# A change to a kernel

A Trainium2 kernel in raw Bass. Each change is traced through the code before it is run; then its result is given, and at the end why.

## The inputs

From the reference program:

~~~python
kernel_name = 'mk_sandwich_d1_jaxref_r4_4d6cee'
~~~

The reference program's inputs, by name, type and shape:

~~~text
L0_attn_x: float32 [8, 512, 256]
L0_attn_norm_w: float32 [256]
L0_attn_norm_b: float32 [256]
L0_attn_in_w: float32 [1024, 256]
L0_attn_in_b: float32 [1024]
L0_attn_conv_w: float32 [512, 1, 4]
L0_attn_conv_b: float32 [512]
L0_attn_xproj_w: float32 [33, 512]
L0_attn_A_log: float32 [16]
L0_attn_D: float32 [512]
L0_attn_out_w: float32 [256, 512]
L0_attn_out_b: float32 [256]
L0_ffn_n1_w: float32 [256]
L0_ffn_n2_w: float32 [256]
L0_ffn_wq: float32 [256, 256]
L0_ffn_wk: float32 [256, 256]
L0_ffn_wv: float32 [256, 256]
L0_ffn_wo: float32 [256, 256]
L0_ffn_qn_w: float32 [16]
L0_ffn_kn_w: float32 [16]
L0_ffn_gate_w: float32 [4, 256]
L0_ffn_e0_up: float32 [512, 256]
L0_ffn_e0_down: float32 [256, 512]
L0_ffn_e1_w1: float32 [512, 256]
L0_ffn_e1_w2: float32 [512, 256]
L0_ffn_e1_down: float32 [256, 512]
L0_ffn_e2_l1: float32 [512, 256]
L0_ffn_e2_l2: float32 [512, 512]
L0_ffn_e2_l3: float32 [512, 512]
L0_ffn_e2_l4: float32 [256, 512]
L0_ffn_e3_down: float32 [256, 256]
L0_ffn_e3_up: float32 [512, 256]
L0_ffn_e3_out: float32 [256, 512]
~~~

## The kernel

This version passes the check below. Parts that the changes do not touch are left out, as marked.

~~~python
from contextlib import ExitStack
import concourse.bass as bass
from concourse import mybir
F32 = mybir.dt.float32
F32R = mybir.dt.float32r
BF16 = mybir.dt.bfloat16
U32 = mybir.dt.uint32
I32 = mybir.dt.int32
ACT = mybir.ActivationFunctionType
ALU = mybir.AluOpType
AX = mybir.AxisListType
P = 128
EPS_LN = 1e-5
EPS_RMS = 1.1920929e-07
MASKED = -1e30
class Links:
    def __init__(self, eng, sem, per):
        self.eng, self.sem, self.per, self.base, self.k = eng, sem, per, 0, 0
    def batch(self, b):
        assert self.k in (0, self.per), (self.k, self.per)
        self.base, self.k = b * self.per, 0
    def __call__(self, ins):
        self.k += 1
        ins.then_inc(self.sem, 1)
        self.eng.wait_ge(self.sem, self.base + self.k)
# ... lines 26 to 69 left out
def alone(eng, passed):
    eng.sem_inc(passed, 1)
# ... lines 72 to 75 left out
def mixer_attention_experts(nc, d, scratch, out):
    B, T, D = d["x"].shape
    NT = T // P
# ... lines 79 to 81 left out
    HD = 16
# ... lines 83 to 86 left out
    ZM = 64
# ... lines 88 to 95 left out
    with ExitStack() as ctx:
        def sem(name):
            return ctx.enter_context(nc.semaphore(name))
# ... lines 99 to 101 left out
        with ExitStack() as first:
            def sb(name, shape, dt=F32):
                return first.enter_context(nc.sbuf_tensor(name, shape, dt))
# ... lines 105 to 118 left out
            for name, n in (("norm_w", KC), ("norm_b", KC), ("in_b", 2 * IC), ("conv_w", 4 * IC),
                            ("conv_b", IC), ("D", IC), ("n1_w", KC), ("qn_w", 1), ("kn_w", 1)):
                at[name] = vecs[:, col:col + n]
                col += n
            b_in = sb("b_in", [P, 2 * IC])
            d2 = sb("d2", [P, IC])
            out_b = sb("out_b", [P, D])
            x = sb("x_sb", [P, NT, D])
            u = sb("u", [P, NT, D])
            z = sb("z", [P, NT, D])
            zT_h, zT_l = sb("zT_h", [P, KC, T], F32R), sb("zT_l", [P, KC, T], F32R)
            xi = sb("xi", [P, IC, T + 3])
            xc = sb("xc", [P, IC, T])
# ... lines 132 to 142 stand in the diff
            ms, rqk, nt = (sb(n, [P, NT * 2 * H]) for n in ("ms", "rqk", "nt"))
            qkT = sb("qkT", [P, 2, 2, T], F32R)
            v2 = sb("v2", [P, NT, D])
            v = sb("v", [P, NT, H, 32])
            qS, kS = sb("qS", [P, SLOTS, 2, T], F32R), sb("kS", [P, SLOTS, 2, T], F32R)
            mxs = sb("mxs", [P, 2, 8])
            nm = sb("nm", [P, 2, 16], F32R)
            nmT = sb("nmT", [16, 2, P], F32R)
            pt = sb("pt", [P, PTS, T])
            oTs = sb("oTs", [P, T])
            rc = sb("rc", [P, NT, 4])
            otok = sb("otok", [P, NT, D])
            oT = sb("oT", [P, KC, T])
            w_stage = pt[:, 0:8, :].rearrange("p s t -> p (s t)")
            win_f = w_stage[:, 0:KC * 2 * DI].rearrange("p (k n) -> p k n", k=KC)
# ... lines 158 to 168 stand in the diff
            def in_order(table):
                return [f"{name}{i}" for slot in range(NPAIR * UNITS) for name in table for i in due(table, name, slot)]
            f_order, o_order = in_order(FRONT), in_order(ODD)
            fb = Banks(banks[0:3], [sem(f"front_full{i}") for i in range(3)],
                       [sem(f"front_moved{i}") for i in range(3)], f_order)
            ob = Banks(banks[3:4], [sem("o_full")], [sem("o_moved")], o_order)
            mx_bank, st_bank = banks[4:6], banks[6:8]
            mx_full, mx_read = sem("mx_full"), sem("mx_read")
            st_full, exp_done = sem("st_full"), sem("exp_done")
            w_loaded, consts, w_hi, bias_mm, w_ready = (
                sem(n) for n in ("w_loaded", "consts", "w_hi", "bias_mm", "w_ready"))
            x_loaded, x1_stored, xin_stored = sem("x_loaded"), sem("x1_stored"), sem("xin_stored")
# ... lines 181 to 186 stand in the diff
            v_placed = sem("v_placed")
            stacked = [sem(f"stacked{i}") for i in range(SLOTS)]
            nm_ready = sem("nm_ready")
            rows = [sem("rows0"), sem("rows1")]
            o_sums, res_loaded, xr_stored = sem("o_sums"), sem("res_loaded"), sem("xr_stored")
            dve_mix, dve_qk, dve_pre = sem("dve_mix"), sem("dve_qk"), sem("dve_pre")
            pool_mix, pool_pre = sem("pool_mix"), sem("pool_pre")
            pool_x, pool_u, dve_x = sem("pool_x"), sem("pool_u"), sem("dve_x")
            passed = sem("passed")
            def units(descending):
                w = (lambda i: (i + 1) * P) if descending else (lambda j: (NT - j) * P)
                full, three, two, one = (3, 2, 1, 0) if descending else (0, 1, 2, 3)
                res = []
# ... lines 200 to 225 left out
            def has_next(b):
                return not isinstance(b, int) or b < B - 1
            def is_first(b):
                return isinstance(b, int) and b == 0
            with nc.Block() as block:
                @block.sync
                def _(sp):
                    for dst, src in ((win_f, d["in_w"]), (wqkv_f, d["wqkv"]), (wout[:], d["out_w"]),
                                     (wo[:], d["wo"]), (wc, d["xproj_w"][:, :, 1 + HD:1 + 2 * HD]),
                                     (vecs[:], d["vecs"]), (out_b[:], d["out_b"])):
                        sp.dma_start(dst, src).then_inc(w_loaded, 16)
                    def store_qk(t, b):
                        for c in range(4):
                            fb.wait_moved(sp, t, f"qt{c}")
                            alone(sp, passed)
                            for part in range(2):
                                if c < 2:
                                    dst = q_dram[one(b), :, part, :, c, :].rearrange("b r d t -> (b r) d t")
                                else:
                                    dst = k_dram[one(b), :, :, part, c - 2, :].rearrange("b r d t -> (b r) d t")
                                sp.dma_start(dst, qkT[:, c % 2, part, :].bitcast(F32)).then_inc(qk_out[c % 2], 16)
                    def stack(b, pair):
                        s = pair % SLOTS
                        if pair == 0:
                            sp.wait_ge(qk_out[0], 64 * b + 64)
                            sp.wait_ge(qk_out[1], 64 * b + 64)
                            alone(sp, passed)
                        if pair >= SLOTS or not is_first(b):
                            sp.wait_ge(st_full, b * PU + (pair - SLOTS + 1) * UNITS)
                            alone(sp, passed)
# ... lines 256 to 263 left out
                    def load_residual(t, b):
                        ob.wait_full(sp, t, "t-1")
                        alone(sp, passed)
                        sp.wait_ge(xin_stored, 16 * (b + 1))
                        alone(sp, passed)
                        sp.dma_start(otok[:], of_batch(xr_dram, b)).then_inc(res_loaded, 16)
                    def store_xr(t, b):
                        ob.wait_moved(sp, t, "wo-1")
                        alone(sp, passed)
# ... lines 273 to 291 left out
                def _(pool):
                    nc.gpsimd.memset(ident[:], 0.0)
                    nc.gpsimd.memset(mask_q[:], 0.0)
                    nc.gpsimd.memset(mask_k[:], 0.0)
                    nc.gpsimd.memset(minus_half[:], -0.5)
                    nc.gpsimd.memset(v[:], 1.0)
                    nc.gpsimd.memset(xi[:], 0.0).then_inc(pool_pre, 1)
                    pool.wait_ge(pool_pre, 1)
                    nc.gpsimd.affine_select(out=ident[:], in_=ident[:], compare_op=ALU.not_equal, fill=1.0,
                                            base=0, pattern=[[-1, P]], channel_multiplier=1)
                    nc.gpsimd.affine_select(out=mask_q[:], in_=mask_q[:], compare_op=ALU.is_ge, fill=MASKED,
                                            base=0, pattern=[[-1, P]], channel_multiplier=1)
                    nc.gpsimd.affine_select(out=mask_k[:], in_=mask_k[:], compare_op=ALU.is_ge, fill=MASKED,
# ... lines 305 to 314 stand in the diff
                        link(tt(t, var, r0, ALU.mult))
                        link(tt(e, t, r0, ALU.mult))
# ... lines 317 to 323 stand in the diff
                                      op0=ALU.subtract, op1=ALU.mult)
                        return last
                    def load_x(b):
                        if not is_first(b):
                            pool.wait_ge(x1_ready, b)
                            alone(pool, passed)
                        pool.dma_start(x[:], of_batch(x_dram, b)).then_inc(x_loaded, 16)
# ... lines 331 to 339 stand in the diff
                        ulink(normed(u, x, mv, 0))
                        for i in range(NT):
                            last = tt(u[:, i, :], u[:, i, :], out_b[:], ALU.add)
                        last.then_inc(ub_ready, 1)
                    def place_v(t, b, tail):
                        fb.wait_moved(pool, t - 1, "v3")
                        fb.wait_moved(pool, t - 1, "v2")
                        fb.wait_moved(pool, t - 1, "v1")
                        if tail is not None:
                            ob.wait_full(pool, t, "pv-0")
                        alone(pool, passed)
                        for i in range(NT):
                            last = nc.gpsimd.tensor_copy(v[:, i, :, 0:HD], v2[:, i, :].rearrange("p (h d) -> p h d", d=HD))
                        last.then_inc(v_placed, 1)
                    def turn(t, tail, att, nxt, qkv, mix):
                        if is_first(mix):
                            load_x(mix)
                            xlink.batch(mix)
                            scales_of_x(mix)
                        if mix is not None:
                            make_u(mix)
                        if att is not None:
                            place_v(t, att, tail)
                        if mix is not None:
                            b = mix
                            link.batch(b)
                            pool.wait_ge(silu_done, b + 1)
                            for c in range(IC):
                                last = tt(sz[:, c, :], sz[:, c, :], xc[:, c, :], ALU.mult)
                            last.then_inc(p_ready, 1)
# ... lines 370 to 381 stand in the diff
                            normed(xin, u, mv1, 3).then_inc(xin_ready, 1)
                            pool.dma_start(of_batch(x1_dram, b), u[:]).then_inc(x1_stored, 16)
                            pool.wait_ge(xin_ready, b + 1)
                            alone(pool, passed)
                            pool.dma_start(of_batch(xr_dram, b), xin).then_inc(xin_stored, 16)
                    all_turns(pool, turn)
                    pool.wait_ge(x1_stored, 16 * B)
                    pool.wait_ge(xin_stored, 16 * B)
                @block.scalar
                def _(act):
                    activation, copy = nc.scalar.activation, ACT.Copy
                    for s in fb.moved + ob.moved:
                        act.sem_inc(s, 1)
                    act.sem_inc(exp_done, 2)
                    act.wait_ge(w_loaded, 16 * 7)
                    activation(win_h[:], win_f, copy)
                    activation(wqkv_h[:], wqkv_f, copy).then_inc(w_hi, 1)
                    act.wait_ge(w_ready, 1)
# ... lines 400 to 405 stand in the diff
                        fb.now_moved(activation(dst, bank[:], ACT.Identity, bias=b_in[:, m:m + 1]), f"in{m}")
                    def silus(t, b):
                        act.wait_ge(conv_done, b + 1)
                        for m in range(3):
                            fb.wait_moved(act, t, f"in{2 * IC - 1 - m}")
                        activation(sz[:], sz[:], ACT.Silu)
                        activation(xc[:], xc[:], ACT.Silu).then_inc(silu_done, 1)
                    def gate(t):
                        bank = fb.wait_full(act, t, "gate0")
                        fb.now_moved(activation(th[:], bank[:], ACT.Tanh, scale=0.5), "gate0")
                    def raw_and_squares(t, b, i):
                        bank = fb.wait_full(act, t, f"qk{i}")
# ... lines 418 to 420 left out
                    def qk_transposed(t, b, c):
                        if c >= 2 or not is_first(b):
                            act.wait_ge(qk_out[c % 2], b * 64 + (c // 2) * 32)
                        move_hi(t, f"qt{c}", qkT[:, c % 2, 0, :], at["qn_w"] if c < 2 else at["kn_w"], qk_hi)
                    def values(t, b, i):
                        bank = fb.wait_full(act, t, f"v{i}")
                        if i == 0 and not is_first(b):
                            act.wait_ge(v_placed, b)
                        fb.now_moved(activation(v2[:, i, :], bank[:, 0:D], copy), f"v{i}")
                    def minus_max(t, b, pair, slot_pair):
                        bank = ob.wait_full(act, t, f"mt{slot_pair - 1}")
                        if pair >= 2 or not is_first(b):
                            act.wait_ge(rows[pair % 2], b * (NPAIR * 8) + (pair // 2) * 16)
                        ob.now_moved(activation(nmT[:, pair % 2, :], bank[0:16, 0:P], copy), f"mt{slot_pair - 1}")
                    def exps(b, pair, n):
                        k = pair * UNITS + n
                        act.wait_ge(st_full, b * PU + k + 1)
                        activation(pt[:, k % PTS, :], st_bank[k % 2][:], ACT.Exp).then_inc(exp_done, 1)
                    def o_move(t, use, dst):
# ... lines 440 to 445 stand in the diff
                                exps(att, p, n)
                            if tail is not None:
                                if due(ODD, "pv-", slot):
                                    o_move(t, "pv-0", oTs[:])
                                for c in due(ODD, "t-", slot):
                                    o_move(t, f"t-{c}", oT[:, c, :])
                            if att is not None:
                                for g in due(ODD, "pv", slot):
                                    o_move(t, f"pv{g}", oTs[:])
                            if n == MT and of_pair(att, nxt, p + 1) is not None:
                                minus_max(t, *of_pair(att, nxt, p + 1), p + 1)
                            if mix is not None:
                                for c in due(FRONT, "zt", slot):
                                    move_hi(t, f"zt{c}", zT_h[:, c, :], at["norm_w"][:, c:c + 1], z_hi)
                                for m in due(FRONT, "in", slot):
                                    in_proj(t, m)
                            if qkv is not None:
                                for c in due(FRONT, "ht", slot):
# ... lines 464 to 469 stand in the diff
                                for i in due(FRONT, "qk", slot):
                                    raw_and_squares(t, qkv, i)
                            if qkv is not None:
                                for i in due(FRONT, "v", slot):
                                    values(t, qkv, i)
                                for c in due(FRONT, "qt", slot):
                                    qk_transposed(t, qkv, c)
# ... lines 477 to 483 stand in the diff
                    dve.sem_inc(sq_summed, 2)
                    nc.vector.memset(qS[:].bitcast(F32), 0.0)
                    nc.vector.memset(kS[0:SR].bitcast(F32), 0.0)
                    nc.vector.memset(kS[SR:P].bitcast(F32), 1.0)
                    dve.wait_ge(w_loaded, 16 * 7)
                    ts(wout[:], wout[:], 0.5, None, op0=ALU.mult)
                    ts(d2[:], at["D"], 2.0, 1.0, op0=ALU.mult, op1=ALU.add)
                    ts(at["qn_w"], at["qn_w"], float(HD) ** -0.5, None, op0=ALU.mult)
                    nc.vector.tensor_reduce(gate_col[:], wc, AX.X, ALU.add).then_inc(dve_pre, 1)
                    dve.wait_ge(dve_pre, 1)
                    for c in range(IC):
                        ts(wgate[:, c, :], gate_col[:, c:c + 1].to_broadcast([P, P]), 1.0 / HD, None, op0=ALU.mult)
                    dve.wait_ge(w_hi, 1)
                    tt(win_l[:], win_f, win_h[:].bitcast(F32), ALU.subtract)
# ... lines 498 to 523 stand in the diff
                        fb.now_moved(stt(dst, bank[:], w, hi.bitcast(F32), ALU.mult, ALU.subtract), use)
                    def conv(t, b, step):
                        if step == 0 and not is_first(b):
                            dve.wait_ge(xin_stored, 16 * b)
                        j = step % 4
                        for m in range(2 * (step // 4), 2 * (step // 4) + 2):
                            w = at["conv_w"][:, 4 * m + j:4 * m + j + 1]
                            if j == 0:
                                fb.wait_moved(dve, t, f"in{m}")
                                last = ts(xc[:, m, :], xi[:, m, 0:T], w, at["conv_b"][:, m:m + 1], op0=ALU.mult, op1=ALU.add)
                            else:
                                last = stt(xc[:, m, :], xi[:, m, j:j + T], w, xc[:, m, :], ALU.mult, ALU.add)
                        if step < 7:
                            link(last)
                        else:
                            last.then_inc(conv_done, 1)
                    def y(t, b):
                        fb.wait_moved(dve, t, "gate0")
                        dve.wait_ge(p_ready, b + 1)
                        for c in range(IC):
                            last = stt(sz[:, c, :], th[:], d2[:, c:c + 1], sz[:, c, :], ALU.add, ALU.mult)
                        last.then_inc(y_ready, 1)
                    def mixer_out(t, b, k):
                        dve.wait_ge(ub_ready, b + 1)
                        bank = fb.wait_full(dve, t, f"out{k}")
                        fb.now_moved(tt(z[:, 2 * k:2 * k + 2, :], bank[:].rearrange("p (i d) -> p i d", d=D),
                                        u[:, 2 * k:2 * k + 2, :], ALU.add), f"out{k}")
# ... lines 551 to 570 stand in the diff
                                                AX.X, ALU.add).then_inc(sq_summed, 1)
                    def guess_rsqrt(b):
                        dve.wait_ge(sq_summed, b * NT + NT + 2)
                        qlink(ts(ms[:], ms[:], 1.0 / HD, EPS_RMS, op0=ALU.mult, op1=ALU.add))
                        qlink(ts(rqk[:].bitcast(I32), ms[:].bitcast(I32), -0.5, float(0x5f3759df), op0=ALU.mult, op1=ALU.add))
                    def newton(b, step):
                        qlink(tt(nt[:], rqk[:], rqk[:], ALU.mult))
                        qlink(stt(nt[:], nt[:], -0.5, ms[:], ALU.mult, ALU.mult))
                        qlink(stt(rqk[:], nt[:], 1.5, rqk[:], ALU.add, ALU.mult))
                    def scale_qk():
                        for i in range(NT):
                            a = qk_raw[:, i, :].rearrange("p (h d) -> p h d", d=HD)
                            last = tt(a, a, rqk[:, i * 2 * H:(i + 1) * 2 * H].unsqueeze(2).to_broadcast([P, 2 * H, HD]), ALU.mult)
# ... lines 584 to 595 left out
                    def minus_max(b, pair):
                        k, m = b * NPAIR + pair, mxs[:, pair % 2, :]
                        dve.wait_ge(mx_read, b * PU + (pair + 1) * UNITS + 2)
                        ts(nm[:, pair % 2, 0:8], m, -1.0, None, op0=ALU.mult).then_inc(nm_ready, 1)
                        dve.wait_ge(nm_ready, 2 * k + 1)
                        stt(nm[:, pair % 2, 8:16], m, -1.0, nm[:, pair % 2, 0:8].bitcast(F32),
                            ALU.mult, ALU.subtract).then_inc(nm_ready, 1)
                    def o_norm(t, b, g, use):
                        bank = ob.wait_full(dve, t, use)[:].rearrange("p (i q e) -> p i q e", q=4, e=32)
                        if g == 0 and not is_first(b):
# ... lines 606 to 608 left out
                        for e in range(2):
                            pair = 2 * g + e
                            dst = otok[:].rearrange("p i (h f) -> p i h f", h=2)[:, :, :, HD * pair:HD * (pair + 1)]
                            last = tt(dst, bank[:, :, 2 * e:2 * e + 2, 0:HD],
                                      rc[:, :, 2 * e:2 * e + 2].unsqueeze(3).to_broadcast([P, NT, 2, HD]), ALU.mult)
                        ob.now_moved(last, use)
                    def wo_add(t, b, k):
                        bank = ob.wait_full(dve, t, f"wo-{k}")
                        dve.wait_ge(res_loaded, 16 * (b + 1))
                        dst = otok[:, 2 * k:2 * k + 2, ZM:]
                        ob.now_moved(tt(dst, bank[:, 0:2 * DO].rearrange("p (i d) -> p i d", d=DO), dst, ALU.add), f"wo-{k}")
                    def turn(t, tail, att, nxt, qkv, mix):
                        if mix is not None:
# ... lines 622 to 628 stand in the diff
                            p, n = slot // UNITS, slot % UNITS
                            if of_pair(att, nxt, p + 2) is not None:
                                maxima(*of_pair(att, nxt, p + 2), n)
                                if n == 4:
                                    minus_max(*of_pair(att, nxt, p + 2))
                            if tail is not None:
                                if due(ODD, "ot-", slot):
                                    o_norm(t, tail, 3, "ot-0")
                                for k in due(ODD, "wo-", slot):
                                    wo_add(t, tail, k)
                            if att is not None:
                                for g in due(ODD, "ot", slot):
                                    o_norm(t, att, g, f"ot{g}")
                            if mix is not None:
                                if slot == Y:
# ... lines 644 to 651 stand in the diff
                            if qkv is not None:
                                for c in due(FRONT, "ht", slot):
                                    move_lo(t, f"ht{c}", zT_l[:, c, :], zT_h[:, c, :], at["n1_w"][:, c:c + 1],
                                            h_hi, qkv * KC + c + 1)
                                for i in due(FRONT, "qk", slot - 1):
                                    sum_squares(t, i)
                                if slot == GUESS:
                                    guess_rsqrt(qkv)
                                for k in range(3):
                                    if slot == (GUESS, *NEWTON)[k]:
                                        newton(qkv, k)
                                if slot == SCALE:
                                    scale_qk()
                                for c in due(FRONT, "qt", slot):
                                    w = at["qn_w"] if c < 2 else at["kn_w"]
                                    move_lo(t, f"qt{c}", qkT[:, c % 2, 1, :], qkT[:, c % 2, 0, :], w, qk_hi, qkv * 4 + c + 1)
                            if mix is not None:
                                step = slot - FRONT["in"][1] - 1
                                if 0 <= step < 8:
                                    conv(t, mix, step)
                                for k in due(FRONT, "out", slot - 1):
# ... lines 673 to 686 stand in the diff
                    mm = nc.tensor.matmul
                    def split(out_ap, stat, mov):
                        for c in range(KC):
                            (sh, sl), (mh, ml) = stat(c), mov(c)
                            for s, m in ((sh, mh), (sh, ml), (sl, mh)):
                                last = mm(out_ap, s, m, start=(c == 0 and s is sh and m is mh), stop=(c == KC - 1 and s is sl))
                        return last
                    def transposes(bank, sources):
                        for i, src in enumerate(sources):
                            last = nc.tensor.transpose(bank[:, i * P:(i + 1) * P], src, ident[:])
                        return last
                    pe.wait_ge(w_loaded, 16 * 7)
# ... lines 699 to 705 left out
                    def z_transposes(t, b, c, src, name, ready):
# ... lines 707 to 709 left out
                        fb.now_full(transposes(bank, [src[:, i, c * P:(c + 1) * P] for i in range(NT)]), f"{name}{c}")
                    def in_proj(t, m):
                        if m == 0:
                            for c in range(KC):
                                fb.wait_moved(pe, t, f"zt{c}")
# ... lines 715 to 718 left out
                    def gate(t, b):
# ... lines 720 to 739 left out
                    def qk(t, i):
                        if i == 0:
                            for c in range(KC):
                                fb.wait_moved(pe, t, f"ht{c}")
# ... lines 744 to 804 left out
                    def turn(t, tail, att, nxt, qkv, mix):
                        fb.start(pe, t)
                        ob.start(pe, t)
                        for slot in range(PU):
# ... lines 809 to 829 left out
                            if mix is not None:
                                for c in due(FRONT, "zt", slot):
                                    z_transposes(t, mix, c, z, "zt", z_ready)
                                for m in due(FRONT, "in", slot):
                                    in_proj(t, m)
                            if qkv is not None:
                                for c in due(FRONT, "ht", slot):
                                    z_transposes(t, qkv, c, hz, "ht", hz_ready)
                            if mix is not None and due(FRONT, "gate", slot):
                                gate(t, mix)
                            if qkv is not None:
                                for i in due(FRONT, "qk", slot):
                                    qk(t, i)
                                for i in due(FRONT, "v", slot):
                                    qkv_product(t, f"v{i}", i, slice(2 * D, 3 * D))
                                for c in due(FRONT, "qt", slot):
                                    qk_transposes(t, qkv, c)
                            if mix is not None:
                                for i in range(2):
                                    for k in due(FRONT, "out", slot - i):
# ... lines 850 to 854 left out
def experts(nc, ctx, d, banks, x1_dram, xr_dram, out_dram):
    B, _, NT, D = out_dram.shape
# ... lines 857 to 860 left out
    ZM = D - DO
    E = 4
    LARGEST = 3.4028234663852886e38
    def sb(name, shape, dt=F32):
        return ctx.enter_context(nc.sbuf_tensor(name, shape, dt))
    def sem(name):
        return ctx.enter_context(nc.semaphore(name))
# ... lines 868 to 894 left out
    st6, mvf = sb("st6_f", [P, NT, 6]), sb("mv_f", [P, NT, 2])
# ... lines 896 to 907 left out
    UB = Banks(banks[0:4], [sem(f"up_full{i}") for i in range(4)], [sem(f"up_moved{i}") for i in range(4)],
               2 + len(up_units))
    DB = Banks(banks[4:7], [sem(f"down_full{i}") for i in range(3)], [sem(f"down_moved{i}") for i in range(3)], 9)
    down_order = [0, 1, 3, 2]
    D_USE = {(e, k): 1 + 2 * n + k for n, e in enumerate(down_order) for k in range(2)}
    w_in = [sem(f"w_in{i}") for i in range(len(UPS))]
    w2_loaded, consts2, w_hi2, w_lo2 = sem("w2_loaded"), sem("consts2"), sem("w_hi2"), sem("w_lo2")
    x_in = [sem("x_in0"), sem("x_in1")]
    sq_in, rms_scale, xz_ready, xf_hi = sem("sq_in"), sem("rms_scale"), sem("xz_ready"), sem("xf_hi")
    exact_ready, lo_ready = sem("exact_ready"), sem("lo_ready")
    shifted, ex_ready = sem("shifted"), sem("ex_ready")
    f_stats, f_scale, out_ready = sem("f_stats"), sem("f_scale"), sem("out_ready")
    stored = [sem("stored0"), sem("stored1")]
    dve2, pool_e1, pool_ef = sem("dve2"), sem("pool_e1"), sem("pool_ef")
    passed2 = sem("passed2")
# ... lines 923 to 929 left out
    with nc.Block() as block:
        @block.sync
        def _(sp):
            for n, s in zip(UPS, w_in):
                sp.dma_start(stage[n], d[n]).then_inc(s, 16)
            for dst, src in [(down[n][:], d[n]) for n in DOWNS] + [(gate_w[:], d["gate_w"]), (n2_w[:], d["n2_w"])]:
                sp.dma_start(dst, src).then_inc(w2_loaded, 16)
# ... lines 937 to 941 left out
            with sp.Fori(0, B // 2 - 1) as k:
                for par in range(2):
                    b = 2 * k + par
                    sp.wait_ge(out_ready, b + 1)
                    alone(sp, passed2)
                    sp.dma_start(of_batch(out_dram, b), x1[:, par, :, :]).then_inc(stored[par], 16)
                    sp.wait_ge(stored[par], 16 * k + 16)
                    alone(sp, passed2)
# ... lines 950 to 958 left out
        def _(pool):
# ... lines 960 to 965 left out
            tt, ts = nc.gpsimd.tensor_tensor, nc.gpsimd.tensor_scalar
            def head(b):
                pool.wait_ge(sq_in, b + 1)
                alone(pool, passed2)
                ts(e1[:], ssx[:], 1.0 / D, EPS_RMS, op0=ALU.mult, op1=ALU.add).then_inc(pool_e1, 1)
                pool.wait_ge(pool_e1, b + 1)
                tt(r2[:], e1[:], minus_half[:], ALU.pow).then_inc(rms_scale, 1)
            def turn(b, nxt, par):
# ... lines 974 to 976 left out
                alone(pool, passed2)
                ts(ef[:], mvf[:, :, 1], EPS_LN, None, op0=ALU.add).then_inc(pool_ef, 1)
                pool.wait_ge(pool_ef, b + 1)
                tt(rf[:], ef[:], minus_half[:], ALU.pow).then_inc(f_scale, 1)
# ... lines 981 to 983 left out
        def _(act):
# ... lines 985 to 992 left out
            def move_xf_hi(b):
                for c in range(KC):
                    t = UB.wait_full(act, b, c)
                    activation(xf[0][:, c, :], t[:], copy, scale=n2_w[:, c:c + 1]).then_inc(xf_hi, 1)
# ... lines 997 to 1032 left out
        def _(dve):
            tt, ts, stt = nc.vector.tensor_tensor, nc.vector.tensor_scalar, nc.vector.scalar_tensor_tensor
            reduce = nc.vector.tensor_reduce
            link = Links(dve, dve2, 16)
            dve.sem_inc(lo_ready, 2)
            def head(b, par):
                dve.wait_ge(rms_scale, b + 1)
                wait_loaded(dve, b, par)
                for i in range(NT):
                    last = ts(xz[:, i, :], xr[:, par, i, :], r2[:, i:i + 1], None, op0=ALU.mult)
                last.then_inc(xz_ready, 1)
            def move_xf_lo(b):
                for c in range(KC):
                    t = UB.wait_full(dve, b, c)
                    dve.wait_ge(xf_hi, b * KC + c + 1)
                    UB.now_moved(stt(xf[1][:, c, :], t[:], n2_w[:, c:c + 1], xf[0][:, c, :].bitcast(F32),
                                     ALU.mult, ALU.subtract), c)
            def wide(a):
                return a.unsqueeze(2).to_broadcast([P, NT, E])
            def logits(b):
# ... lines 1053 to 1057 left out
                link(tt(finite[:], raw[:], raw[:], ALU.is_equal))
                alone(dve, passed2)
                link(nc.vector.copy_predicated(lg[:], finite[:], raw[:]))
                link(ts(lg[:], lg[:], LARGEST, -LARGEST, op0=ALU.min, op1=ALU.max))
                link(reduce(m1[:], lg[:], AX.X, ALU.max))
                tt(dl[:], lg[:], wide(m1[:]), ALU.subtract).then_inc(shifted, 1)
            def choose(b):
                dve.wait_ge(ex_ready, b + 1)
                link(reduce(s1[:], ex[:], AX.X, ALU.add))
                link(nc.vector.reciprocal(i1[:], s1[:]))
                link(tt(pr[:], ex[:], wide(i1[:]), ALU.mult))
                for e in range(E):
                    if e > 0:
                        last = tt(beats[:, :, e, 0:e], pr[:, :, 0:e], pr[:, :, e:e + 1].to_broadcast([P, NT, e]), ALU.is_ge)
                    if e < E - 1:
                        last = tt(beats[:, :, e, e + 1:], pr[:, :, e + 1:], pr[:, :, e:e + 1].to_broadcast([P, NT, E - 1 - e]), ALU.is_gt)
                link(last)
                link(reduce(rank[:], beats[:], AX.X, ALU.add))
                link(stt(wts[:], rank[:], 2.0, pr[:], ALU.is_lt, ALU.mult))
                link(reduce(s2[:], wts[:], AX.X, ALU.add))
                link(ts(s2[:], s2[:], 1e-8, None, op0=ALU.add))
                link(nc.vector.reciprocal(i2[:], s2[:]))
                link(tt(wts[:], wts[:], wide(i2[:]), ALU.mult))
            def up(b, n, count):
                name, m, _, kind = up_units[n]
                if kind == "split":
# ... lines 1084 to 1087 left out
                    tt(split_into[name][1][:, m, :], exact[:, k % 2, :], split_into[name][0][:, m, :].bitcast(F32),
                       ALU.subtract).then_inc(lo_ready, 1)
                elif kind == "times":
                    t = UB.wait_full(dve, b, 2 + n)
                    UB.wait_moved(dve, b, 1 + n)
                    UB.now_moved(tt(hid[1][:, m, :], t[:], gates[:, m % 2, :], ALU.mult), 2 + n)
            def combine(b, par):
                for n, e in enumerate(down_order):
                    for k in range(2):
# ... lines 1097 to 1099 left out
                        for i in range(2):
                            acc = xr[:, par, 2 * k + i, ZM:]
                            last = stt(acc, t[:, i * DO:(i + 1) * DO], wts[:, 2 * k + i, e:e + 1], acc, ALU.mult, ALU.add)
                        DB.now_moved(last, D_USE[e, k])
            def last_norm(b, par):
                for k in range(2):
                    DB.wait_moved(dve, b, D_USE[down_order[-1], k])
                for i in range(NT):
                    last = nc.vector.bn_stats(st6[:, i, :], xr[:, par, i, :])
                link(last)
                alone(dve, passed2)
                for i in range(NT):
                    last = nc.vector.bn_aggr(mvf[:, i, :], st6[:, i, :])
                last.then_inc(f_stats, 1)
                dve.wait_ge(f_scale, b + 1)
                for i in range(NT):
                    last = ts(xr[:, par, i, :], xr[:, par, i, :], mvf[:, i, 0:1], rf[:, i:i + 1], op0=ALU.subtract, op1=ALU.mult)
                link(last)
                tt(x1[:, par, :, :], x1[:, par, :, :], xr[:, par, :, :], ALU.add).then_inc(out_ready, 1)
            def turn(b, nxt, par):
                link.batch(b)
# ... lines 1121 to 1134 left out
            for n, name in enumerate(UPS):
                dve.wait_ge(w_hi2, n + 1)
                tt(up_l[name][:], stage[name], up_h[name][:].bitcast(F32), ALU.subtract).then_inc(w_lo2, 1)
# ... lines 1138 to 1141 left out
        def _(pe):
# ... lines 1143 to 1150 left out
            def gate(b):
# ... lines 1152 to 1187 left out
            def turn(b, nxt, par):
                gate(b)
# ... lines 1190 to 1240 left out
~~~

## The check

Each version is built for the chip and then run in the instruction-level simulator with its race detector on. The run must end, and the outputs must be finite and agree with the reference within bounds. A version can fail by a data race, a semaphore race, a deadlock, NaN or inf, wrong values, a read of memory that it has not written, or a refusal by the build. The simulator fills memory that was never written with NaN and refuses most reads of bytes that still belong to an earlier tile.

## Change 1, to the kernel above

~~~diff
--- before.py
+++ after.py
@@ -132,11 +132,11 @@
             xin = xc[:, 0:2, :].rearrange("p c t -> p (c t)").rearrange("p (i d) -> p i d", d=D)
             sz = sb("sz", [P, IC, T])
             th = sb("th", [P, T])
-            st6 = sb("st6", [P, NT, 6])
+            st6 = sb("st6", [P, 3, NT, 6])
             mv = sb("mv", [P, NT, 2])
             mv1 = sb("mv1", [P, NT, 2])
             mvf = sb("mvf", [P, NT, 2])
-            sm = sb("sm", [P, 8, NT])
+            sm = sb("sm", [P, 11, NT])
             hz = sb("hz", [P, NT, D])
             qk_raw = sb("qk_raw", [P, NT, 2 * D])
             sq = sb("sq", [P, 2, T])
@@ -158,11 +158,11 @@
             wqkv_f = w_stage[:, KC * 2 * DI:KC * 2 * DI + KC * 3 * D].rearrange("p (k n) -> p k n", k=KC)
             wc = pt[:, 8:8 + IC * HD // T + 1, :].rearrange("p s t -> p (s t)")[:, 0:IC * HD].rearrange("p (c d) -> p c d", c=IC)
             MT = 1
-            FRONT = {"zt": [0, 0], "in": [3, 4, 5, 6, 7, 8, 9, 10], "ht": [12, 12], "gate": [15],
+            FRONT = {"zt": [0, 0], "in": [2, 3, 4, 5, 6, 7, 8, 9], "ht": [12, 12], "gate": [15],
                      "qk": [14, 14, 14, 16], "v": [27, 28, 29, 30], "qt": [22, 22, 24, 25], "out": [18, 20]}
             ODD = {"pv-": [2], "ot-": [4], "t-": [7, 9], "wo-": [12, 17], "pv": [14, 24, 34], "ot": [22, 27, 38],
                    "mt": [UNITS * p + MT for p in range(NPAIR)]}
-            SILU, Y, STATS_OUT, X1, HZ, STATS, NORM = 13, 16, 23, 26, 33, 34, 37
+            SILU, Y, STATS_OUT, X1, HZ, STATS, NORM = 13, 16, 23, 25, 32, 33, 37
             GUESS, NEWTON, SCALE = 17, (18, 18), 19
             def due(table, name, slot):
                 return [i for i, s in enumerate(table[name]) if s == slot]
@@ -181,6 +181,7 @@
             stats, scales, z_ready, z_hi = sem("stats"), sem("scales"), sem("z_ready"), sem("z_hi")
             conv_done, silu_done, p_ready, y_ready = (
                 sem(n) for n in ("conv_done", "silu_done", "p_ready", "y_ready"))
+            out_normed = sem("out_normed")
             ub_ready, x1_ready, xin_ready, hz_ready = sem("ub_ready"), sem("x1_ready"), sem("xin_ready"), sem("hz_ready")
             h_hi, sq_summed, qk_normed, qk_hi = sem("h_hi"), sem("sq_summed"), sem("qk_normed"), sem("qk_hi")
             qk_out = [sem("qk_out0"), sem("qk_out1")]
@@ -305,10 +306,14 @@
                                             base=0, pattern=[[1, P]], channel_multiplier=-1).then_inc(pool_pre, 1)
                     pool.wait_ge(pool_pre, 2)
                     nc.gpsimd.tensor_copy(ident16[:], ident[:]).then_inc(consts, 1)
-                    link, xlink, ulink = Links(pool, pool_mix, 7), Links(pool, pool_x, 6), Links(pool, pool_u, 1)
+                    link, xlink, ulink = Links(pool, pool_mix, 11), Links(pool, pool_x, 8), Links(pool, pool_u, 1)
                     tt, ts = nc.gpsimd.tensor_tensor, nc.gpsimd.tensor_scalar
                     half = minus_half
-                    def two_norms(link, m_v, r0, rs, eps_out):
+                    def shift(link, m_v, r, minus_mr):
+                        link(tt(sm[:, 7, :], m_v[:, :, 0], r, ALU.mult))
+                        alone(pool, passed)
+                        ts(minus_mr, sm[:, 7, :], -1.0, None, op0=ALU.mult).then_inc(scales, 1)
+                    def two_norms(link, m_v, r0, rs, minus_mr, eps_out):
                         var, e, t = m_v[:, :, 1], sm[:, 6, :], sm[:, 7, :]
                         link(ts(e, var, EPS_LN, None, op0=ALU.add))
                         link(tt(r0, e, half[:, 0:NT], ALU.pow))
@@ -317,7 +322,8 @@
                         alone(pool, passed)
                         link(ts(t, e, eps_out, None, op0=ALU.add))
                         link(tt(e, t, half[:, 0:NT], ALU.pow))
-                        tt(rs, e, r0, ALU.mult).then_inc(scales, 1)
+                        link(tt(rs, e, r0, ALU.mult))
+                        shift(link, m_v, rs, minus_mr)
                     def normed(dst, src, m_v, scale):
                         for i in range(NT):
                             last = ts(dst[:, i, :], src[:, i, :], m_v[:, i, 0:1], sm[:, scale, i:i + 1],
@@ -331,9 +337,10 @@
                     def scales_of_x(b):
                         pool.wait_ge(stats, b * 3 + 1)
                         alone(pool, passed)
-                        two_norms(xlink, mv, sm[:, 0, :], sm[:, 1, :], EPS_LN)
+                        two_norms(xlink, mv, sm[:, 0, :], sm[:, 1, :], sm[:, 8, :], EPS_LN)
                     def make_u(b):
                         if not is_first(b):
+                            pool.wait_ge(hz_ready, b)
                             pool.wait_ge(x1_stored, 16 * b)
                             alone(pool, passed)
                         ulink.batch(b)
@@ -370,12 +377,13 @@
                             pool.wait_ge(stats, b * 3 + 2)
                             alone(pool, passed)
                             link(ts(sm[:, 6, :], mvf[:, :, 1], EPS_LN, None, op0=ALU.add))
-                            tt(sm[:, 2, :], sm[:, 6, :], half[:, 0:NT], ALU.pow).then_inc(scales, 1)
+                            link(tt(sm[:, 2, :], sm[:, 6, :], half[:, 0:NT], ALU.pow))
+                            shift(link, mvf, sm[:, 2, :], sm[:, 9, :])
                             if has_next(b):
                                 load_x(b + 1)
                             pool.wait_ge(stats, b * 3 + 3)
                             alone(pool, passed)
-                            two_norms(link, mv1, sm[:, 3, :], sm[:, 4, :], EPS_RMS)
+                            two_norms(link, mv1, sm[:, 3, :], sm[:, 4, :], sm[:, 10, :], EPS_RMS)
                             if has_next(b):
                                 xlink.batch(b + 1)
                                 scales_of_x(b + 1)
@@ -400,6 +408,20 @@
                     def move_hi(t, use, dst, w, ready):
                         bank = fb.wait_full(act, t, use)
                         activation(dst, bank[:], copy, scale=w).then_inc(ready, 1)
+                    def normed(b, which, dst, src, r, minus_mr):
+                        act.wait_ge(scales, b * 3 + which + 1)
+                        for i in range(NT):
+                            last = activation(dst[:, i, :], src[:, i, :], ACT.Identity, scale=sm[:, r, i:i + 1],
+                                              bias=sm[:, minus_mr, i:i + 1])
+                        return last
+                    def make_z(b):
+                        if not is_first(b):
+                            act.wait_ge(x1_ready, b)
+                        normed(b, 0, z, x, 1, 8).then_inc(z_ready, 1)
+                    def norm_out(b):
+                        normed(b, 1, z, z, 2, 9).then_inc(out_normed, 1)
+                    def make_h(b):
+                        normed(b, 2, hz, u, 4, 10).then_inc(hz_ready, 1)
                     def in_proj(t, m):
                         bank = fb.wait_full(act, t, f"in{m}")
                         dst = xi[:, m, 3:] if m < IC else sz[:, m - IC, :]
@@ -440,6 +462,8 @@
                         bank = ob.wait_full(act, t, use)
                         ob.now_moved(activation(dst, bank[:], copy), use)
                     def turn(t, tail, att, nxt, qkv, mix):
+                        if is_first(mix):
+                            make_z(mix)
                         for slot in range(PU):
                             p, n = slot // UNITS, slot % UNITS
                             if att is not None:
@@ -464,6 +488,12 @@
                                     move_hi(t, f"ht{c}", zT_h[:, c, :], at["n1_w"][:, c:c + 1], h_hi)
                             if mix is not None and slot == SILU:
                                 silus(t, mix)
+                            if mix is not None and slot == X1:
+                                norm_out(mix)
+                            if mix is not None and slot == HZ:
+                                make_h(mix)
+                            if mix is not None and slot == NORM and has_next(mix):
+                                make_z(mix + 1)
                             if mix is not None and due(FRONT, "gate", slot):
                                 gate(t)
                             if qkv is not None:
@@ -477,7 +507,7 @@
                     all_turns(act, turn)
                 @block.vector
                 def _(dve):
-                    link, qlink = Links(dve, dve_mix, 2 + 7 + 1), Links(dve, dve_qk, 11)
+                    link, qlink = Links(dve, dve_mix, 2 + 7), Links(dve, dve_qk, 11)
                     xlink = Links(dve, dve_x, 1)
                     tt, ts, stt = nc.vector.tensor_tensor, nc.vector.tensor_scalar, nc.vector.scalar_tensor_tensor
                     dve.sem_inc(mx_read, 2)
@@ -498,26 +528,18 @@
                     tt(wqkv_l[:], wqkv_f, wqkv_h[:].bitcast(F32), ALU.subtract)
                     dve.wait_ge(bias_mm, 1)
                     tt(b_in[:], mx_bank[0][:, 0:2 * IC], at["in_b"], ALU.add).then_inc(w_ready, 1)
-                    def normed(dst, src, m_v, scale):
+                    def row_stats(link, src, m_v, which):
                         for i in range(NT):
-                            last = ts(dst[:, i, :], src[:, i, :], m_v[:, i, 0:1], sm[:, scale, i:i + 1],
-                                      op0=ALU.subtract, op1=ALU.mult)
-                        return last
-                    def row_stats(link, src, m_v):
-                        for i in range(NT):
-                            last = nc.vector.bn_stats(st6[:, i, :], src[:, i, :])
+                            last = nc.vector.bn_stats(st6[:, which, i, :], src[:, i, :])
                         link(last)
                         alone(dve, passed)
                         for i in range(NT):
-                            last = nc.vector.bn_aggr(m_v[:, i, :], st6[:, i, :])
+                            last = nc.vector.bn_aggr(m_v[:, i, :], st6[:, which, i, :])
                         last.then_inc(stats, 1)
                     def norm_in(b):
                         dve.wait_ge(x_loaded, 16 * (b + 1))
                         xlink.batch(b)
-                        row_stats(xlink, x, mv)
-                    def make_z(b):
-                        dve.wait_ge(scales, b * 3 + 1)
-                        normed(z, x, mv, 1).then_inc(z_ready, 1)
+                        row_stats(xlink, x, mv, 0)
                     def move_lo(t, use, dst, hi, w, ready, count):
                         bank = fb.wait_full(dve, t, use)
                         dve.wait_ge(ready, count)
@@ -551,20 +573,15 @@
                     def out_stats(t):
                         fb.wait_moved(dve, t, "out0")
                         fb.wait_moved(dve, t, "out1")
-                        row_stats(link, z, mvf)
-                    def make_x1(b):
-                        dve.wait_ge(scales, b * 3 + 2)
-                        link(normed(z, z, mvf, 2))
+                        row_stats(link, z, mvf, 1)
                     def add_x1(b, i):
+                        dve.wait_ge(out_normed, b + 1)
                         ins = tt(u[:, 2 * i:2 * i + 2, :], x[:, 2 * i:2 * i + 2, :], z[:, 2 * i:2 * i + 2, :], ALU.add)
                         if i == 1:
                             ins.then_inc(x1_ready, 1)
                     def x1_stats(b):
                         dve.wait_ge(x1_ready, b + 1)
-                        row_stats(link, u, mv1)
-                    def make_h(b):
-                        dve.wait_ge(scales, b * 3 + 3)
-                        normed(hz, u, mv1, 4).then_inc(hz_ready, 1)
+                        row_stats(link, u, mv1, 2)
                     def sum_squares(t, i):
                         fb.wait_moved(dve, t, f"qk{i}")
                         nc.vector.tensor_reduce(ms[:, i * 2 * H:(i + 1) * 2 * H], sq[:, i % 2, :].rearrange("p (h d) -> p h d", d=HD),
@@ -622,7 +639,6 @@
                             link.batch(mix)
                         if is_first(mix):
                             norm_in(mix)
-                            make_z(mix)
                         if qkv is not None:
                             qlink.batch(qkv)
                         for slot in range(PU):
@@ -644,8 +660,6 @@
                                     y(t, mix)
                                 if slot == STATS and has_next(mix):
                                     norm_in(mix + 1)
-                                if slot == NORM and has_next(mix):
-                                    make_z(mix + 1)
                                 for c in due(FRONT, "zt", slot):
                                     move_lo(t, f"zt{c}", zT_l[:, c, :], zT_h[:, c, :], at["norm_w"][:, c:c + 1],
                                             z_hi, mix * KC + c + 1)
@@ -673,14 +687,10 @@
                                     mixer_out(t, mix, k)
                                 if slot == STATS_OUT:
                                     out_stats(t)
-                                if slot == X1:
-                                    make_x1(mix)
                                 if slot in (X1 + 1, X1 + 2):
                                     add_x1(mix, slot - X1 - 1)
                                 if slot == X1 + 3:
                                     x1_stats(mix)
-                                if slot == HZ:
-                                    make_h(mix)
                     all_turns(dve, turn)
                 @block.tensor
                 def _(pe):
~~~

### Trace

1. Hunks in order.
 - `st6` becomes `[P, 3, NT, 6]`; `sm` gets 11 rows.
 - "in" moves to slots 2..9; X1, HZ and STATS become 25, 32 and 33.
 - New semaphore `out_normed`.
 - Pool: `link` 11, `xlink` 8; new `shift`, writing `sm` rows 8, 9 and 10.
 - `two_norms` links `rs` and ends in `shift`.
 - `make_u` gains a wait on `hz_ready`.
 - ACT gains `normed`, `make_z`, `norm_out` and `make_h`, with their calls.
 - DVE loses those three normalizations, `link` goes to 9, `row_stats` takes `which`, and `add_x1` waits on `out_normed`.

2. Links totals. `two_norms` links `e`, `r0`, `t`, `e`, `t`, `e`: six, which matched the old 6. With `rs` and the product in `shift` it is 8, so `xlink` is right. Pool `link` per batch: 2 for `sm[6]` and `sm[2]`, 1 in `shift`, 8 in `two_norms`, giving 11. DVE `link`: conv steps 0..6 give 7, `out_stats` 1, `x1_stats` 1, giving 9. Every `batch` assertion holds.

3. Increments of `scales`. Only the last `ts(minus_mr, ...)` of each `shift` carries one, so there are three per batch. For b=0 the values are 1 (x), 2 (out), 3 (x1), then 4 for the x of batch 1. ACT waits `b * 3 + which + 1`: 1, 2, 3, then 4 for `make_z(1)`. A middle batch 5 gives 16, 17, 18 and then 19. At the last batch `has_next` is false on both engines. At each increment `rs` is complete through its link, and `minus_mr` is the instruction that increments, so ACT reads finished rows.

4. Is `sm[:, 7, :]` overwritten while the final `ts` still reads it? After `shift` on `mv1`, `scales_of_x(b+1)` first writes row 6, then `r0`, each followed by a wait, and only then row 7. The GpSimd queue is FIFO, and the Trainium skill (GPSIMD Engine Reference) warns only that different cores are unordered; each core here keeps its own 16 partitions. Row 6's last reader is the linked `rs`. Nothing is overwritten early.

5. DVE no longer waits on `scales`. Which buffers lost protection?
 - `mv`: `norm_in(b+1)` in slot 33 writes it. Pool's last read for b is `normed(u, x, mv, 0)`, before `ub_ready`, which `mixer_out` awaited.
 - `mvf`: `out_stats(b+1)` writes it. Pool's read in `shift(mvf)` for b precedes `scales` 3b+2, then `out_normed`, awaited in `add_x1(b)`.
 - `mv1`: Pool reads it in `normed(xin, u, mv1, 3)` as well; `conv` step 0 of the next batch waits `xin_stored`, issued after that read.
 - `st6`: separate thirds, and each next use of a third is a whole batch later on the same FIFO engine, with linked instructions between.
 All four are ordered by other waits.

6. `z`. `make_z(b+1)` in slot 37 overwrites it. Its readers are PE transposes (before `mixer_out`), `bn_stats`, ACT's `norm_out`, and `add_x1`, whose second half raises `x1_ready`; ACT waits `x1_ready` to b+1 for that batch. `norm_out` rewrites `z` in place: the DVE path is `mixer_out`, linked `bn_stats`, `stats` 3b+2, Pool, `scales` 3b+2. `add_x1` then waits `out_normed` b+1, and its increment sits on the last of NT activations on an engine whose queue the skill calls strict FIFO.

7. `x`. ACT now reads it in `make_z(b)`. `load_x(b+1)` waits `x1_ready` b+1, which follows `out_normed` b+1, which follows `make_z(b)` on ACT. The first read on ACT follows `x_loaded`, DVE stats and `scales` 1, so the data has landed. Ordered.

8. `u` and `hz`. `make_h(b)` reads `u`; Pool's `make_u(b+1)` now waits `hz_ready` at b+1, the count after batches 0..b. That same wait protects rows 4 and 10 from the next `two_norms`. Rows 1 and 8 are rewritten only after later `stats` values that descend from `z_ready`; rows 2 and 9 after `add_x1` waited `out_normed`. `hz` is overwritten in slot 32, after ACT awaited both "ht" banks in slot 12 of that turn, thus after PE read the previous `hz`.

9. Can the waits form a cycle? ACT slot 25 needs Pool, which needs DVE slot 23; DVE slot 23 uses "out" banks moved in slots 19 and 21 and ACT work of slots up to 23. DVE slot 26 needs ACT slot 25. ACT slot 32 needs Pool after `load_x` (`x1_ready`, DVE slot 27) and `stats` 3b+3 (DVE slot 28). ACT slot 37 needs DVE slot 33, and the DMA behind it was issued after slot 27. All edges run to earlier slots. At the first turn ACT's `make_z(0)` waits on Pool and on DVE's `norm_in(0)`, both before their slot work. PE's matching lines are partly left out, but none needs a later ACT slot in what is printed.

10. The "in" shift. Bank order stays zt0, zt1, in0..in7, ht0, since slots 2..9 lie between 0 and 12. `conv` steps run in slots 4..11; step 0 waits in0 and in1 (slots 2 and 3), step 4 in slot 8 waits in2 and in3. `conv_done` comes before SILU at 13. ACT's write of `xi` follows the previous batch's `conv_done`, awaited in `silus`. In slot 2 "pv-" is on the other bank set and ACT handles it before "in". No bank order changes.

11. Semaphore uniqueness. `stats` may now reach 3b+4 before Pool waits for 3b+3, but all increments come from DVE in order, so the third always meets that wait. `out_normed` has one writer.

12. Legality and values. ACTIVATE computes `func(scale * in + bias)` and takes both as `[128,1]` pointers (the skill's ScalarE page); all operands are fp32 in SBUF. The result is x·r − m·r, equal to (x − m)·r up to fp32 rounding. Row indices reach 10 of 11. Growth with NT=4 is 192 + 48 bytes per partition. `shift` puts `alone` before its `ts`, as `two_norms` does.

13. Weighing. No fault was found. The riskiest new access is ACT's read of `u` in `make_h` against Pool's next `make_u`; it is closed by `pool.wait_ge(hz_ready, b)`. Close behind is `make_z` overwriting `z`, closed by `act.wait_ge(x1_ready, b)`. The forecast is that the version passes, the residual risk being in left-out lines and memory totals.

Verdict before the run: it passes the check (chance of passing: 88 in 100).

### Result

The version passed the check.

## Why change 1 passed

A near version failed with a data race:

~~~text
RaceCondition: Single-core race (core 0)
WRITE(u) without proper synchronization with prior op READ(u) which is Activation instruction #24, but this WRITE is only synchronized with Activation instructions through #23.
Prior Instruction I-1140 : ACT Activation wait:S[scales]>=3 out=[dt.float32@hz_set:[[1024, 128], [1, 256]]] in=[dt.float32@u_set:[[1024, 128], [1, 256]], dt.float32@sm_set+40:[[44, 128], [1, 1]], dt.float32@sm_set+16:[[44, 128], [1, 1]], 0] func=ActivationFunctionType.Identity 
[cut]
~~~

From that version to this one:

~~~diff
--- before.py
+++ after.py
@@ -341,4 +341,5 @@
                     def make_u(b):
                         if not is_first(b):
+                            pool.wait_ge(hz_ready, b)
                             pool.wait_ge(x1_stored, 16 * b)
                             alone(pool, passed)
~~~

The easiest place to break is `u`. Before the change, `make_h` ran on DVE in slot `HZ` (33), ahead of `norm_in` in slot `STATS` (34). Pool's wait for that `norm_in`'s `stats` increment, inside `scales_of_x(b + 1)`, therefore also came after the reads of `u`.

Now ACT reads `u` in `normed(b, 2, hz, u, 4, 10)`, and no `stats` value that Pool awaits before `make_u(b + 1)` covers these ACT reads. `x1_stored` covers only the DMA's read. The order comes from `pool.wait_ge(hz_ready, b)` ahead of `ulink(normed(u, x, mv, 0))`. `hz_ready` sits on the last of the NT activations. For batch 1 the wait is for 1, which only `make_h(0)` supplies.

The near version differs by that wait alone. Its message names the prior reader: an ACT Identity with `wait:S[scales]>=3`, `u_set` in, `hz_set` out, and `sm_set+40` and `sm_set+16`. With NT = 4 these are rows 10 and 4, so it is `make_h(0)`. The writer's line is cut; it is likely Pool's `make_u(1)`. Its ACT coverage ends at #23, one short of the reader, #24.

The deciding rule comes from the message: a write on one engine must be synchronized with another engine's earlier read. The architecture page agrees that engines order only through semaphores.

The trace in hindsight. The forecast was right. Step 8 decided it: it matched the new ACT read of `u` with `pool.wait_ge(hz_ready, b)`, and step 13 ranked that access first, which the near run confirms. The recount holds: 8, 11 and 9 links; `scales` 1, 2, 3, 4, and 16 to 19 at batch 5; conv in slots 4 to 11; growth of 192 + 48 bytes. Step 9 leaned on left-out PE lines for the absence of a cycle, and the left-out memory totals stayed open; the pass settles both for the simulator and the build. Nothing was run on a chip.

To carry over. When a read moves from one engine to another, list every later writer of that buffer and check that a wait, a chain of waits or an explicit drain orders it after the new reader's completion, because waits that covered the old engine may no longer cover the read.
